# A change to a kernel

A Trainium2 kernel in raw Bass. Each change is traced through the code before it is run; then its result is given, and at the end why.

## The inputs

From the reference program:

~~~python
kernel_name = 'mk_dlrm_tower_d1_rec_r8_1dcc26'
~~~

The reference program's inputs, by name, type and shape:

~~~text
dense_ctx: float32 [512, 16]
ids: int32 [512, 32]
tbl_0: float32 [12500, 256]
tbl_1: float32 [1250, 256]
tbl_2: float32 [12500, 256]
tbl_3: float32 [1000, 256]
tbl_4: float32 [12500, 256]
tbl_5: float32 [1250, 256]
tbl_6: float32 [1250, 256]
tbl_7: float32 [1250, 256]
tbl_8: float32 [1250, 256]
tbl_9: float32 [12500, 256]
tbl_10: float32 [12500, 256]
tbl_11: float32 [1250, 256]
tbl_12: float32 [1000, 256]
tbl_13: float32 [1000, 256]
tbl_14: float32 [1250, 256]
tbl_15: float32 [1250, 256]
tbl_16: float32 [12500, 256]
tbl_17: float32 [12500, 256]
tbl_18: float32 [1250, 256]
tbl_19: float32 [1000, 256]
tbl_20: float32 [12500, 256]
tbl_21: float32 [1250, 256]
tbl_22: float32 [1250, 256]
tbl_23: float32 [1250, 256]
tbl_24: float32 [1000, 256]
tbl_25: float32 [1250, 256]
tbl_26: float32 [1250, 256]
tbl_27: float32 [1250, 256]
tbl_28: float32 [1000, 256]
tbl_29: float32 [1000, 256]
tbl_30: float32 [1000, 256]
tbl_31: float32 [1250, 256]
W_top1: float32 [512, 512]
b_top1: float32 [512]
W_top2: float32 [512, 256]
b_top2: float32 [256]
W_top3: float32 [256, 1]
~~~

## The kernel

This version passes the check below.

~~~python
from contextlib import ExitStack
import concourse.bass as bass
import numpy as np
from concourse import mybir
F32 = mybir.dt.float32
I32 = mybir.dt.int32
ALU = mybir.AluOpType
ACT = mybir.ActivationFunctionType
P = 128
B = 512
F = 32
D = 256
KD = D // P
CTX = 16
H1, H2 = 512, 256
KH1, KH2 = H1 // P, H2 // P
J = P // F
TILES = B // J
UNIT = 8
UNITS = TILES // UNIT
GRAM_PAIRS = TILES // 2
RING = 8
XT_RING = 12
S = F // 2
Q = 4
MM = S // Q
N = 128
WARM = 14
WARM_EARLY = 6
BATCHES = 4
BT = TILES // BATCHES
HOT = (0, 1, 2)
ROUNDS = ((0, 1), (2,))
LAST = BATCHES - 1
HOT_ROWS = (1000, 1000, 1000, 1250)
HF = len(HOT_ROWS)
HOT_FIELD = F - HF
CHUNKS = [-(-r // P) for r in HOT_ROWS]
CHUNK_AT = [sum(CHUNKS[:f]) for f in range(HF)]
MOST = max(CHUNKS)
def chunk_rows(f, c):
    return min(P, HOT_ROWS[f] - P * c)
A = 4
GATHERS = HOT_FIELD // A
FIRST = BT // UNIT * (HOT[-1] + 1)
ORDER = [FIRST] + list(range(FIRST)) + list(range(FIRST + 1, UNITS))
PAIR = []
for u in ORDER:
    b, v = divmod(u, BT // UNIT)
    if b not in HOT:
        PAIR += [(b, UNIT // 2 * v + t) for t in range(UNIT // 2)]
    elif v % 2 == 0:
        PAIR += [(b, v // 2, i) for i in range(GATHERS)]
PAIRS = len(PAIR)
LAST_PAIR = PAIRS - 1
PLAIN = [p for p in range(PAIRS) if PAIR[p][0] not in HOT]
def product_pair(i):
    return UNIT // 2 * ORDER[i // (UNIT // 2)] + i % (UNIT // 2)
def gram_of(p):
    b, t = PAIR[p]
    return next(i for i in range(GRAM_PAIRS) if product_pair(i) == BT // 2 * b + t)
def pairs_before(i):
    b, t = divmod(product_pair(i), BT // 2)
    return PAIR.index((b, t // UNIT, GATHERS - 1) if b in HOT else (b, t)) + 1
APART = 2
RELU1, LAYER2, RELU2, LAYER3, KEEP = 4, 5, 6, 7, 8
SHARE = 24
HOT_FROM = 2
HOT_LIST = [(r, f, k, c) for r in range(len(ROUNDS)) for f in range(HF) for k in range(KD) for c in range(CHUNKS[f])]
SPREAD_AT = (0, 19)
ROUND_FROM = (HOT_FROM, 21)
GRAMS, TURN, HOTS = [], [], []
HOT_BEGINS, HOT_ENDS = {}, {}
TURNED, PAIR_COST = 2, 4
def group(i):
    many = UNIT // 2 if i < UNIT // 2 * (1 + UNITS // BATCHES * len(HOT)) else 2
    return list(range(i, min(i // many * many + many, GRAM_PAIRS)))
def layer_passes(step):
    return sum({LAYER2: 16, LAYER3: 4}.get(step - t, 10 if 0 <= step - t < 4 else 0) for t in TURN)
def round_of(b):
    return next(r for r in range(len(ROUNDS)) if b in ROUNDS[r])
def gram_passes(due):
    return TURNED + PAIR_COST * len(due) if due else 0
def can_multiply(i, step):
    b = product_pair(i) // (BT // 2)
    if b in HOT and HOT_ENDS.get(HF * round_of(b) + HF - 1, step) + 1 >= step:
        return False
    return pairs_before(i) + (step < PAIRS - 12) <= step
for step in range(PAIRS):
    at = sum(map(len, GRAMS))
    due = group(at)
    if (not all(can_multiply(i, step) for i in due) or 4 + gram_passes(due) + layer_passes(step) > SHARE
            or step < PAIRS - 12 and any(len(g) > 2 for g in GRAMS[-1:])):
        due = []
    GRAMS.append(due)
    TURN += [step + APART for i in due if product_pair(i) % (BT // 2) == BT // 2 - 1 and product_pair(i) < GRAM_PAIRS - 1]
    left = HOT_LIST[sum(map(len, HOTS)):]
    free = SHARE - 4 - gram_passes(due) - layer_passes(step)
    HOTS.append([])
    for r, f, k, c in left:
        free -= 2 * len(ROUNDS[r])
        if free < 0 or step < ROUND_FROM[r]:
            break
        HOTS[step].append((r, f, k, c))
        HOT_BEGINS.setdefault(HF * r + f, step)
        if (k, c) == (KD - 1, CHUNKS[f] - 1):
            HOT_ENDS[HF * r + f] = step
ENDED = [[i // 4 for i in GRAMS[step] if i % 4 == 3] for step in range(PAIRS)]
LAST_UNIT = UNITS - 1
HOT_TILES = BT * len(HOT)
CELLS = [(j, q) for j in range(J) for q in range(Q)]
DVE_CELLS, ACT_CELLS = CELLS[:7], CELLS[7:]
LAST_CELLS = [CELLS[:7], CELLS[7:13], CELLS[13:]]
LANE = np.arange(F)[:, None]
SLOT = np.arange(S)[None, :]
TAKES_UPPER = np.where(LANE < S, LANE >= SLOT, LANE - S < SLOT)
def samples(batch):
    return slice(batch * N, (batch + 1) * N)
def dlrm_tower(nc, table, ids, eye, takes_upper, ctx_t, w1z, w1c, b1, w2, b2, w3, y):
    with ExitStack() as stack:
        def sbuf(name, shape, dt=F32):
            return stack.enter_context(nc.sbuf_tensor(name, shape, dt))
        def psum(name, shape):
            return stack.enter_context(nc.psum_tensor(name, shape, F32))
        def sem(name):
            return stack.enter_context(nc.semaphore(name))
        ids_sb = sbuf("ids_sb", [P, B // J + 1], I32)
        row_number = sbuf("row_number", [P, B // J], I32)
        rows = sbuf("rows", [P, RING, D])
        identity = sbuf("identity", [P, P])
        b1_sb = sbuf("b1_sb", [P, KH1])
        b2_sb = sbuf("b2_sb", [P, KH2])
        w3_sb = sbuf("w3_sb", [P, KH2])
        upper_sb = sbuf("upper_sb", [P, UNIT, S], I32)
        row_number_t = sbuf("row_number_t", [P, len(HOT), F], I32)
        hot_number = sbuf("hot_number", [P, len(HOT), J, GATHERS], I32)
        hot_ids = sbuf("hot_ids", [P, HOT_TILES])
        hot_ids_apart = [sbuf(f"hot_ids_apart{r}", [P, J, HF, BT * len(ROUNDS[r])]) for r in range(len(ROUNDS))]
        ones = sbuf("ones", [P, P])
        row_in_chunk = sbuf("row_in_chunk", [P, MOST], I32)
        table_row = sbuf("table_row", [P, MOST])
        hot_table = sbuf("hot_table", [P, sum(CHUNKS), D])
        one_hot = sbuf("one_hot", [P, 2, MOST, len(ROUNDS[0]), J, F])
        hot_xt = sbuf("hot_xt", [P, len(ROUNDS[0]), J, KD, F, F])
        xt = sbuf("xt", [P, XT_RING, 2, KD, P])
        slots = sbuf("slots", [P, 2, UNIT, S])
        z = sbuf("z", [P, MM, B])
        ctx_sb = sbuf("ctx_sb", [P, B])
        w1c_sb = sbuf("w1c_sb", [P, H1])
        w1z_sb = sbuf("w1z_sb", [P, MM, H1])
        w2_sb = sbuf("w2_sb", [P, KH1, H2])
        h1_sb = sbuf("h1_sb", [P, KH1, N])
        h2_sb = sbuf("h2_sb", [P, KH2, N])
        y_sb = sbuf("y_sb", [1, B])
        xt_ps = [psum(f"xt_ps{i}", [P, 2, KD, P]) for i in range(2)]
        gram_ps = [psum(f"gram_ps{i}", [P, 2 * UNIT, F]) for i in range(2)]
        mlp_ps = psum("mlp_ps", [P, 4, N])
        hot_ps = psum("hot_ps", [P, KD, len(ROUNDS[0]) * N])
        spread_ps = psum("spread_ps", [P, 2, J // 2 * HF * BT * len(ROUNDS[0])])
        ids_loaded = sem("ids_loaded")
        identity_loaded = sem("identity_loaded")
        upper_loaded = sem("upper_loaded")
        ctx_loaded = sem("ctx_loaded")
        ctx_cleared = sem("ctx_cleared")
        w1_loaded = sem("w1_loaded")
        b1_loaded = sem("b1_loaded")
        b2_loaded = sem("b2_loaded")
        w3_loaded = sem("w3_loaded")
        w2_loaded = sem("w2_loaded")
        ids_apart = sem("ids_apart")
        ids_spread = sem("ids_spread")
        hot_loaded = [sem(f"hot_table{f}_loaded") for f in range(HF)]
        rows_in_chunk = sem("rows_in_chunk")
        one_hot_ready = sem("one_hot_ready")
        hot_done = sem("hot_fields_done")
        hot_copied = sem("hot_fields_copied")
        turned = sem("row_numbers_turned")
        hot_numbered = sem("hot_numbered")
        numbered = sem("numbered")
        rows_landed = [sem(f"rows_landed{i}") for i in range(RING)]
        transposed = sem("pairs_transposed")
        xt_ready = [sem("xt_even_ready"), sem("xt_odd_ready")]
        last_xt_ready = [sem("xt_126_ready"), sem("xt_127_ready")]
        gram_ready = sem("gram_pairs_ready")
        lower_ready = sem("lower_slots_ready")
        slots_ready = sem("slots_ready")
        z_dve = sem("z_dve")
        z_act = sem("z_act")
        z_pool = sem("z_pool")
        h1_done = sem("h1_done")
        h1_ready = sem("h1_ready")
        h2_done = sem("h2_done")
        h2_ready = sem("h2_ready")
        y_done = sem("y_done")
        y_ready = sem("y_ready")
        y_stored = sem("y_stored")
        def h1_ps(batch, n):
            if batch == LAST and n == 1:
                return xt_ps[1][:, 0, 0, :]
            if batch == LAST and n > 1:
                return spread_ps[:, n - 2, 0:N]
            return mlp_ps[:, n, :]
        def tile_ps(n):
            if n == 2 * PAIRS - 1:
                return hot_ps[:, :, 0:P]
            return xt_ps[n // 2 % 2][:, n % 2]
        last_products = xt_ps[0][:, 1, 0, 0:2 * F].rearrange("p (g f) -> p g f", f=F)
        def product_ps(t):
            if t >= TILES - 2:
                return last_products[:, t % 2, :]
            return gram_ps[ORDER.index(t // UNIT) % 2][:, t % UNIT, :]
        def h2_ps(batch, n):
            if batch == LAST and n == 1:
                return hot_ps[:, 0, 0:N]
            return mlp_ps[:, 2 + n, :]
        def y_ps(batch):
            return mlp_ps[0:1, 0, :]
        def field_ps(r, f):
            if f % 2 == (0 if r == 0 else 1):
                return hot_ps[:, :, 0:N * len(ROUNDS[r])]
            bank = spread_ps[:, 1] if r else mlp_ps[:].rearrange("p h n -> p (h n)")
            return bank[:, 0:KD * N * len(ROUNDS[r])].rearrange("p (k n) -> p k n", k=KD)
        def numbers_ps(r):
            return spread_ps[:, 0:len(ROUNDS[r])].rearrange("p h n -> p (h n)").rearrange(
                "p (j f t) -> p j f t", j=J, f=HF)
        def place_of(b):
            return b - ROUNDS[round_of(b)][0]
        block = stack.enter_context(nc.Block())
        @block.sync
        def _(sp):
            sp.dma_start(ids_sb[:], ids).then_inc(ids_loaded, 16)
            sp.dma_start(identity[:], eye).then_inc(identity_loaded, 16)
            def load_table(f):
                at = table.shape[0] - sum(HOT_ROWS[f:])
                full = HOT_ROWS[f] // P
                held = hot_table[:, CHUNK_AT[f]:CHUNK_AT[f + 1] if f + 1 < HF else sum(CHUNKS), :]
                sp.dma_start(held[:, 0:full, :], table[at:at + P * full, :].rearrange("(c p) d -> p c d", p=P)
                             ).then_inc(hot_loaded[f], 16)
                sp.dma_start(held[0:chunk_rows(f, full), full, :], table[at + P * full:at + HOT_ROWS[f], :]
                             ).then_inc(hot_loaded[f], 16)
            sp.wait_ge(rows_landed[0], 16)
            load_table(0)
            sp.wait_ge(transposed, 2)
            sp.dma_start(upper_sb[:], takes_upper).then_inc(upper_loaded, 16)
            sp.wait_ge(transposed, 3)
            load_table(1)
            sp.wait_ge(transposed, 6)
            load_table(2)
            sp.wait_ge(transposed, 9)
            load_table(3)
            sp.wait_ge(transposed, 12)
            sp.dma_start(w1z_sb[:], w1z).then_inc(w1_loaded, 16)
            sp.wait_ge(ctx_cleared, 1)
            sp.dma_start(ctx_sb[0:CTX, :], ctx_t).then_inc(ctx_loaded, 16)
            sp.dma_start(w1c_sb[0:CTX, :], w1c).then_inc(ctx_loaded, 16)
            sp.dma_start(b1_sb[:], b1).then_inc(b1_loaded, 16)
            sp.dma_start(w2_sb[:], w2.rearrange("(k p) n -> p k n", p=P)).then_inc(w2_loaded, 16)
            sp.dma_start(b2_sb[:], b2).then_inc(b2_loaded, 16)
            sp.dma_start(w3_sb[:], w3).then_inc(w3_loaded, 16)
            sp.wait_ge(y_ready, LAST + 1)
            sp.dma_start(y.rearrange("b o -> o b"), y_sb[:]).then_inc(y_stored, 16)
            sp.wait_ge(y_stored, 16)
        def spread(engine, copy, cells, done, u):
            engine.wait_ge(slots_ready, u + 1 if u < LAST_UNIT else u + 2)
            b, v = divmod(ORDER[u], BT // UNIT)
            for j, q in cells:
                held = slots[F * j:F * j + F, u % 2].rearrange("p g (m q) -> p m g q", q=Q)
                if b in HOT:
                    to = z[F * q:F * q + F, :, samples(b)].rearrange("p m (g j v) -> p m g j v", j=J, v=J)[:, :, :, j, v]
                else:
                    to = z[F * q:F * q + F].rearrange("p m (g j) -> p m g j", j=J)[
                        :, :, UNIT * ORDER[u]:UNIT * (ORDER[u] + 1), j]
                last = copy(to, held[:, :, :, q])
            last.then_inc(done, 1)
        @block.gpsimd
        def _(pool):
            nc.gpsimd.iota(row_in_chunk[:], [[P, MOST]], base=0, channel_multiplier=1).then_inc(rows_in_chunk, 1)
            def gather(n, numbers):
                nc.gpsimd.indirect_dma_start(
                    rows[:, n % RING, :], None, table, bass.IndirectOffsetOnAxis(ap=numbers, axis=0),
                ).then_inc(rows_landed[n % RING], 16)
            for p in range(PAIRS):
                if p == 0 or p == PLAIN[UNIT // 2]:
                    pool.wait_ge(numbered, 1 if p == 0 else 3)
                if p >= RING // 2:
                    pool.wait_ge(transposed, p - RING // 2 + 1)
                b = PAIR[p][0]
                if b in HOT and PAIR[p][1:] == (0, 0):
                    pool.wait_ge(hot_numbered, HOT.index(b) + 1)
                for n in range(2):
                    if b in HOT:
                        v, i = PAIR[p][1:]
                        gather(2 * p + n, hot_number[:, HOT.index(b), 2 * v + n, i:i + 1])
                    else:
                        t = BT * b + 2 * PAIR[p][1] + n
                        gather(2 * p + n, row_number[:, t:t + 1])
            pool.wait_ge(transposed, PAIRS + 1)
            spread(pool, nc.gpsimd.tensor_copy, DVE_CELLS, z_pool, LAST_UNIT - 1)
            spread(pool, nc.gpsimd.tensor_copy, LAST_CELLS[2], z_pool, LAST_UNIT)
        def copy_pair(engine, copy, p):
            engine.wait_ge(transposed, p + 1)
            if PAIR[p][0] in HOT:
                b, v, i = PAIR[p]
                if round_of(b):
                    engine.wait_ge(gram_ready, UNIT // 2 * (ORDER.index(2 * v + 1) + 1))
                to = hot_xt[:, place_of(b), 2 * v:2 * v + 2, :, :, A * i:A * (i + 1)].rearrange("p j k s a -> p (j k) a s")
                held = xt_ps[p % 2][:].rearrange("p n k (a s) -> p (n k) a s", a=A)
                copy(to, held).then_inc(xt_ready[p % 2], 1)
                return
            place = PLAIN.index(p)
            if place >= XT_RING:
                engine.wait_ge(gram_ready, gram_of(PLAIN[place - XT_RING]) + 1)
            copy(xt[:, place % XT_RING], xt_ps[p % 2][:]).then_inc(xt_ready[p % 2], 1)
        LAST_PLACE = len(PLAIN) - 1
        def copy_last(engine, copy, i):
            engine.wait_ge(gram_ready, gram_of(PLAIN[LAST_PLACE - XT_RING]) + 1)
            engine.wait_ge(transposed, LAST_PAIR + 1 + i)
            copy(xt[:, LAST_PLACE % XT_RING, i], tile_ps(2 * LAST_PAIR + i)).then_inc(last_xt_ready[i], 1)
        ALL, FIRST_SIX, LAST_TWO = slice(0, UNIT), slice(0, UNIT - 2), slice(UNIT - 2, UNIT)
        @block.vector
        def _(dve):
            def take(u, tiles, products, pairs, part):
                dve.wait_ge(gram_ready, pairs)
                if u >= 2:
                    dve.wait_ge(z_dve, u - 1)
                    dve.wait_ge(z_act, u - 1)
                nc.vector.tensor_copy(slots[:, u % 2, tiles, :], products[:, :, 0:S]).then_inc(lower_ready, 1)
                dve.wait_ge(upper_loaded, 16)
                dve.wait_ge(lower_ready, part)
                nc.vector.copy_predicated(slots[:, u % 2, tiles, :], upper_sb[:, tiles, :],
                                          products[:, :, S:F]).then_inc(slots_ready, 1)
            def relu2(batch, n):
                dve.wait_ge(b2_loaded, 16)
                dve.wait_ge(h2_done, batch * KH2 + (n + 1 if batch == LAST else KH2))
                nc.vector.tensor_scalar(h2_sb[:, n, 0:N], h2_ps(batch, n), b2_sb[:, n:n + 1], 0.0,
                                        ALU.add, ALU.max).then_inc(h2_ready, 1)
            def keep_y(batch):
                dve.wait_ge(y_done, batch + 1)
                nc.vector.tensor_copy(y_sb[0:1, samples(batch)], y_ps(batch)).then_inc(y_ready, 1)
            def unit(u):
                take(u, ALL, gram_ps[u % 2][:, ALL], UNIT // 2 * (u + 1), u + 1)
                if u < LAST_UNIT - 1:
                    spread(dve, nc.vector.tensor_copy, DVE_CELLS, z_dve, u)
            dve.wait_ge(ids_loaded, 16)
            def number(tiles):
                some = ids_sb[:, tiles]
                nc.vector.tensor_tensor(row_number[:, tiles], some, ids_sb[:, TILES:TILES + 1].broadcast_to(some.shape),
                                        ALU.add).then_inc(numbered, 1)
            number(slice(UNIT * FIRST, UNIT * (FIRST + 1)))
            number(slice(0, UNIT * FIRST))
            nc.vector.memset(ones[:], 1.0)
            nc.vector.tensor_copy(hot_ids[:], ids_sb[:, BT * HOT[0]:BT * (HOT[-1] + 1)]).then_inc(ids_apart, 1)
            dve.wait_ge(identity_loaded, 16)
            dve.wait_ge(ids_apart, 1)
            own = identity[:].rearrange("p (j f) -> p j f", j=J)[:, :, HOT_FIELD:F]
            def set_apart(r):
                to = hot_ids_apart[r]
                held = hot_ids[:, BT * ROUNDS[r][0]:BT * (ROUNDS[r][-1] + 1)]
                nc.vector.tensor_tensor(to[:], held[:, None, None, :].broadcast_to(to.shape),
                                        own[:, :, :, None].broadcast_to(to.shape), ALU.mult).then_inc(ids_apart, 1)
            set_apart(0)
            dve.wait_ge(rows_in_chunk, 1)
            nc.vector.tensor_copy(table_row[:], row_in_chunk[:]).then_inc(ids_apart, 1)
            dve.wait_ge(numbered, 2)
            for h, b in enumerate(HOT):
                nc.vector.transpose(row_number_t[:, h, :], row_number[:, BT * b:BT * (b + 1)]).then_inc(turned, 1)
            def number_hot(h):
                dve.wait_ge(turned, h + 1)
                for a in range(A):
                    for j in range(J):
                        done = nc.vector.tensor_copy(hot_number[F * a:F * a + F, h, j, :],
                                                     row_number_t[F * j:F * j + F, h, a:HOT_FIELD:A])
                done.then_inc(hot_numbered, 1)
            number_hot(0)
            def mark(n):
                r, f = divmod(n, HF)
                c = CHUNKS[f]
                if f == 0:
                    dve.wait_ge(ids_spread, r + 1)
                if n == 0:
                    dve.wait_ge(ids_apart, 3)
                if n >= 2:
                    dve.wait_ge(hot_done, n - 1)
                for h in range(len(ROUNDS[r])):
                    to = one_hot[:, f % 2, 0:c, h]
                    numbers = numbers_ps(r)[:, :, f, BT * h:BT * (h + 1)]
                    done = nc.vector.tensor_tensor(to, numbers[:, None].broadcast_to(to.shape),
                                                   table_row[:, 0:c, None, None].broadcast_to(to.shape), ALU.is_equal)
                done.then_inc(one_hot_ready, 1)
            for p in range(LAST_PAIR):
                if p % 2 == 0:
                    copy_pair(dve, nc.vector.tensor_copy, p)
                for u in ENDED[p]:
                    unit(u)
                if p == UNIT:
                    number_hot(1)
                if p == 2 * UNIT:
                    number_hot(2)
                if p == UNIT + 4:
                    set_apart(1)
                    number(slice(UNIT * (FIRST + 1), TILES))
                    nc.vector.memset(ctx_sb[:], 0.0)
                    nc.vector.memset(w1c_sb[:], 0.0).then_inc(ctx_cleared, 1)
                for field in HOT_BEGINS:
                    if p == (ROUND_FROM[field // HF] - 2 if field % HF < 2 else HOT_ENDS[field - 2] + 1):
                        mark(field)
                for batch in range(LAST):
                    if p == TURN[batch] + RELU2:
                        for n in range(KH2):
                            relu2(batch, n)
                    if p == TURN[batch] + KEEP:
                        keep_y(batch)
            copy_last(dve, nc.vector.tensor_copy, 1)
            for batch in range(LAST):
                if TURN[batch] + KEEP >= LAST_PAIR:
                    keep_y(batch)
            take(LAST_UNIT, FIRST_SIX, gram_ps[LAST_UNIT % 2][:, FIRST_SIX], GRAM_PAIRS - 1, UNITS)
            take(LAST_UNIT, LAST_TWO, last_products, GRAM_PAIRS, UNITS + 1)
            spread(dve, nc.vector.tensor_copy, LAST_CELLS[0], z_dve, LAST_UNIT)
            for n in range(KH2):
                relu2(LAST, n)
            keep_y(LAST)
        @block.scalar
        def _(act):
            def relu1(batch, n):
                act.wait_ge(b1_loaded, 16)
                act.wait_ge(h1_done, batch * KH1 + (n + 1 if batch == LAST else KH1))
                nc.scalar.activation(h1_sb[:, n, 0:N], h1_ps(batch, n), ACT.Relu,
                                     bias=b1_sb[:, n:n + 1]).then_inc(h1_ready, 1)
            def copy_hot(r, f):
                act.wait_ge(hot_done, HF * r + f + 1)
                if r and f == 0:
                    act.wait_ge(gram_ready, UNIT // 2 * (ORDER.index(BT // UNIT - 1) + 1))
                nc.scalar.copy(hot_xt[:, 0:len(ROUNDS[r]), :, :, :, HOT_FIELD + f].rearrange("p h j k s -> p (h j) k s"),
                               field_ps(r, f).rearrange("p k (g s) -> p g k s", s=F)).then_inc(hot_copied, 1)
            for p in range(LAST_PAIR):
                if p % 2 == 1:
                    copy_pair(act, nc.scalar.copy, p)
                for field in HOT_ENDS:
                    if p == HOT_ENDS[field] + 1:
                        copy_hot(*divmod(field, HF))
                for u in ENDED[p - 1] if p else []:
                    spread(act, nc.scalar.copy, ACT_CELLS, z_act, u)
                for batch in range(LAST):
                    if p == TURN[batch] + RELU1:
                        for n in range(KH1):
                            relu1(batch, n)
            copy_last(act, nc.scalar.copy, 0)
            spread(act, nc.scalar.copy, LAST_CELLS[1], z_act, LAST_UNIT)
            for n in range(KH1):
                relu1(LAST, n)
        @block.tensor
        def _(pe):
            def transpose(n):
                pe.wait_ge(rows_landed[n % RING], 16 * (n // RING + 1))
                for k in range(KD):
                    done = nc.tensor.transpose(tile_ps(n)[:, k, :], rows[:, n % RING, k * P:(k + 1) * P], identity[:])
                return done
            def transposes(p):
                if p >= 2:
                    pe.wait_ge(xt_ready[p % 2], p // 2)
                transpose(2 * p)
                transpose(2 * p + 1).then_inc(transposed, 1)
            def product(t):
                b, rest = divmod(t, BT)
                for k in range(KD):
                    if b in HOT:
                        v, g = divmod(rest, UNIT)
                        x = hot_xt[:, place_of(b), v, k, J * g:J * (g + 1), :].rearrange("p s f -> p (s f)")
                    else:
                        x = xt[:, PLAIN.index(PAIR.index((b, rest // 2))) % XT_RING, t % 2, k, :]
                    for j in range(J):
                        own = x[:, F * j:F * j + F]
                        done = nc.tensor.matmul(product_ps(t)[F * j:F * j + F, :], own, own,
                                                start=(k == 0), stop=(k == KD - 1))
                return done
            def hot(r, f, k, c):
                if k == 0 and c == 0:
                    pe.wait_ge(hot_loaded[f], 32)
                    pe.wait_ge(one_hot_ready, HF * r + f + 1)
                    if HF * r + f >= 2:
                        pe.wait_ge(hot_copied, HF * r + f - 1)
                rows_held = chunk_rows(f, c)
                done = nc.tensor.matmul(field_ps(r, f)[:, k, :],
                                        hot_table[0:rows_held, CHUNK_AT[f] + c, k * P:(k + 1) * P],
                                        one_hot[0:rows_held, f % 2, c, 0:len(ROUNDS[r])].rearrange("p h j s -> p (h j s)"),
                                        start=(c == 0), stop=(c == CHUNKS[f] - 1))
                if k == KD - 1 and c == CHUNKS[f] - 1:
                    done.then_inc(hot_done, 1)
            def spread_ids(r):
                if r == 0:
                    pe.wait_ge(ids_apart, 2)
                else:
                    pe.wait_ge(ids_apart, 4)
                    pe.wait_ge(one_hot_ready, HF * r)
                per_bank = J // len(ROUNDS[r])
                for h in range(len(ROUNDS[r])):
                    done = nc.tensor.matmul(spread_ps[:, h], ones[:],
                                            hot_ids_apart[r][:, per_bank * h:per_bank * (h + 1)].rearrange("p j f t -> p (j f t)"),
                                            start=True, stop=True)
                done.then_inc(ids_spread, 1)
            def gram(i):
                u, q = i // 4, product_pair(i)
                last = pairs_before(i) - 1
                if q // (BT // 2) in HOT:
                    if q % 4 == 0:
                        pe.wait_ge(xt_ready[0], last // 2 + 1)
                        pe.wait_ge(xt_ready[1], (last + 1) // 2)
                        pe.wait_ge(hot_copied, HF * (round_of(q // (BT // 2)) + 1))
                else:
                    pe.wait_ge(xt_ready[last % 2], last // 2 + 1)
                if i % 4 == 0 and u >= 2:
                    pe.wait_ge(slots_ready, u - 1)
                product(2 * q)
                product(2 * q + 1).then_inc(gram_ready, 1)
            def last_gram():
                pe.wait_ge(last_xt_ready[0], 1)
                product(TILES - 2)
                pe.wait_ge(last_xt_ready[1], 1)
                product(TILES - 1).then_inc(gram_ready, 1)
            def context(batch, n):
                pe.wait_ge(ctx_loaded, 32)
                if n == 0:
                    if batch:
                        pe.wait_ge(y_ready, batch)
                    else:
                        pe.wait_ge(hot_copied, HF)
                nc.tensor.matmul(h1_ps(batch, n), w1c_sb[:, n * P:(n + 1) * P], ctx_sb[:, samples(batch)],
                                 start=True, stop=False)
            def z_complete(batch):
                pe.wait_ge(w1_loaded, 16)
                units = max(map(ORDER.index, range(BT // UNIT * batch, BT // UNIT * (batch + 1)))) + 1
                pe.wait_ge(z_dve, units - (batch == LAST))
                pe.wait_ge(z_act, units)
                if batch == LAST:
                    pe.wait_ge(z_pool, 2)
            def layer1(batch, n):
                for m in range(MM):
                    done = nc.tensor.matmul(h1_ps(batch, n), w1z_sb[:, m, n * P:(n + 1) * P], z[:, m, samples(batch)],
                                            start=False, stop=(m == MM - 1))
                done.then_inc(h1_done, 1)
            def layer2(batch, n, chunks):
                pe.wait_ge(w2_loaded, 16)
                for k in chunks:
                    pe.wait_ge(h1_ready, batch * KH1 + (k + 1))
                    last = nc.tensor.matmul(h2_ps(batch, n), w2_sb[:, k, n * P:(n + 1) * P],
                                            h1_sb[:, k, 0:N], start=(k == 0), stop=(k == KH1 - 1))
                    if k == KH1 - 1:
                        last.then_inc(h2_done, 1)
            def layer3(batch):
                pe.wait_ge(w3_loaded, 16)
                for k in range(KH2):
                    pe.wait_ge(h2_ready, batch * KH2 + (k + 1 if batch == LAST else KH2))
                    last = nc.tensor.matmul(y_ps(batch), w3_sb[:, k:k + 1], h2_sb[:, k, 0:N], start=(k == 0),
                                            stop=(k == KH2 - 1))
                last.then_inc(y_done, 1)
            pe.wait_ge(identity_loaded, 16)
            for _ in range(WARM_EARLY):
                nc.tensor.transpose(hot_ps[:, 1, 0:N], identity[:], identity[:])
            for p in range(LAST_PAIR):
                transposes(p)
                for r in range(len(ROUNDS)):
                    if p == SPREAD_AT[r]:
                        spread_ids(r)
                for i in GRAMS[p]:
                    gram(i)
                for batch in range(LAST):
                    n = p - TURN[batch]
                    if 0 <= n < KH1:
                        if n == 0:
                            z_complete(batch)
                        context(batch, n)
                        layer1(batch, n)
                    if n == LAYER2:
                        pe.wait_ge(h1_ready, batch * KH1 + KH1)
                        for i in range(KH2):
                            layer2(batch, i, range(KH1))
                    if n == LAYER3:
                        layer3(batch)
                for r, f, k, c in HOTS[p]:
                    hot(r, f, k, c)
            pe.wait_ge(xt_ready[1], LAST_PAIR // 2)
            transpose(2 * LAST_PAIR).then_inc(transposed, 1)
            for i in range(sum(map(len, GRAMS[:LAST_PAIR])), GRAM_PAIRS - 1):
                gram(i)
            pe.wait_ge(hot_copied, HF * len(ROUNDS))
            transpose(2 * LAST_PAIR + 1).then_inc(transposed, 1)
            last_gram()
            pe.wait_ge(last_xt_ready[0], 1)
            pe.wait_ge(last_xt_ready[1], 1)
            pe.wait_ge(one_hot_ready, HF * len(ROUNDS))
            pe.wait_ge(hot_copied, HF * len(ROUNDS))
            for n in range(KH1):
                context(LAST, n)
            for _ in range(WARM):
                nc.tensor.transpose(hot_ps[:, 1, 0:N], identity[:], identity[:])
            z_complete(LAST)
            layer1(LAST, 0)
            for k in range(KH1):
                if k + 1 < KH1:
                    layer1(LAST, k + 1)
                for n in range(KH2):
                    layer2(LAST, n, [k])
            layer3(LAST)
def kernel(**inputs):
    import concourse.bacc as bacc
    from concourse.bass_utils import run_bass_kernel_spmd
    tables = [np.asarray(inputs[f"tbl_{f}"]) for f in range(F)]
    first_row = np.concatenate([[0], np.cumsum([t.shape[0] for t in tables])[:-1]]).astype(np.int32)
    w1 = np.asarray(inputs["W_top1"])
    pair_row = np.zeros((F, F), np.int64)
    pair_row[np.triu_indices(F, k=1)] = np.arange(F * (F - 1) // 2)
    w1z = np.zeros((P, MM, H1), w1.dtype)
    for lane in range(F):
        for slot in range(S):
            other = slot + S * int(TAKES_UPPER[lane, slot])
            if lane != other and not (lane >= S and other == lane - S):
                w1z[F * (slot % Q) + lane, slot // Q] = w1[pair_row[min(lane, other), max(lane, other)]]
    arrays = {
        "table": np.concatenate(tables),
        "ids": np.concatenate([np.asarray(inputs["ids"]).reshape(B // J, P).T, np.tile(first_row, J)[:, None]], axis=1),
        "eye": np.eye(P, dtype=np.float32),
        "takes_upper": np.repeat(np.tile(TAKES_UPPER.astype(np.int32), (J, 1))[:, None, :], UNIT, axis=1),
        "ctx_t": np.ascontiguousarray(np.asarray(inputs["dense_ctx"]).T),
        "w1z": w1z,
        "w1c": np.ascontiguousarray(w1[F * (F - 1) // 2:]),
        "b1": np.ascontiguousarray(np.asarray(inputs["b_top1"]).reshape(KH1, P).T),
        "w2": np.asarray(inputs["W_top2"]),
        "b2": np.ascontiguousarray(np.asarray(inputs["b_top2"]).reshape(KH2, P).T),
        "w3": np.ascontiguousarray(np.asarray(inputs["W_top3"]).reshape(KH2, P).T),
    }
    nc = bacc.Bacc("TRN2", target_bir_lowering=False, num_devices=1)
    drams = [nc.dram_tensor(f"in_{name}", a.shape, mybir.dt.from_np(a.dtype), kind="ExternalInput").ap()
             for name, a in arrays.items()]
    y = nc.dram_tensor("out_y", (B, 1), F32, kind="ExternalOutput").ap()
    dlrm_tower(nc, *drams, y)
    result = run_bass_kernel_spmd(nc, [{f"in_{name}": a for name, a in arrays.items()}], core_ids=[0])
    return result.results[0]["out_y"]
~~~

## The check

Each version is built for the chip and then run in the instruction-level simulator with its race detector on. The run must end, and the outputs must be finite and agree with the reference within bounds. A version can fail by a data race, a semaphore race, a deadlock, NaN or inf, wrong values, a read of memory that it has not written, or a refusal by the build. The simulator fills memory that was never written with NaN and refuses most reads of bytes that still belong to an earlier tile.

## Change 1, to the kernel above

~~~diff
--- before.py
+++ after.py
@@ -64,14 +64,14 @@
     return PAIR.index((b, t // UNIT, GATHERS - 1) if b in HOT else (b, t)) + 1
 APART = 2
 RELU1, LAYER2, RELU2, LAYER3, KEEP = 4, 5, 6, 7, 8
-SHARE = 24
+SHARE = 22
 HOT_FROM = 2
 HOT_LIST = [(r, f, k, c) for r in range(len(ROUNDS)) for f in range(HF) for k in range(KD) for c in range(CHUNKS[f])]
 SPREAD_AT = (0, 19)
 ROUND_FROM = (HOT_FROM, 21)
 GRAMS, TURN, HOTS = [], [], []
 HOT_BEGINS, HOT_ENDS = {}, {}
-TURNED, PAIR_COST = 2, 4
+TURNED, PAIR_COST = 2, 3
 def group(i):
     many = UNIT // 2 if i < UNIT // 2 * (1 + UNITS // BATCHES * len(HOT)) else 2
     return list(range(i, min(i // many * many + many, GRAM_PAIRS)))
~~~

### Trace

1. The diff has two value changes. `SHARE = 22` lowers the passes allowed per step. `TURNED, PAIR_COST = 2, 3` lowers the counted cost of a gram pair. Both feed the loop that builds `GRAMS`, `TURN`, `HOTS`, `HOT_BEGINS` and `HOT_ENDS`. They therefore move the PE order and many triggers on DVE and ACT. No buffer, shape or semaphore is edited.

2. Constants. UNITS=16, GRAM_PAIRS=64, CHUNKS=[8,8,8,10], ORDER=[12,0..11,13,14,15], PAIRS=58. `pairs_before` is 1..4 for grams 0..3, 11 for grams 4..11 and 18 for grams 12..19. Each round of `HOT_LIST` has 16+16+16+20=68 items. A group of four now costs 2+12=14 passes, so 4+14=18 fits in 22. With a group, 4 passes stay free; without one, 18. A round-0 item costs 4 and a round-1 item costs 2.

3. Round 0 by hand. Steps 2, 3, 4 place 4 items each (12). Step 5 issues grams 0..3, as 4+1<=5, and one item (13). Steps 6..18 place 4 each (65). Step 19 places the last 3. The ends are HOT_ENDS[0]=6, [1]=10, [2]=14, [3]=19.

4. Does the later round-0 end collide with `SPREAD_AT` step 19? `spread_ids(1)` waits `one_hot_ready` 4. `mark(3)` runs at DVE p=HOT_ENDS[1]+1=11 and waits `hot_done` 2, which PE step 10 gives, so this is met. `mark(5)` at DVE p=19 waits `hot_done` 4, given at the end of PE step 19. Of the copies, `transposes(19)` there needs only ACT's pair 17, so DVE stalls briefly and goes on.

5. Round-0 copies: `copy_hot` runs at ACT p=7, 11, 15, 20. Field 2 starts at PE step 10 and needs `hot_copied` 1. Field 3 starts at step 14 and needs 2. Both copies come from earlier ACT positions.

6. Batch-0 grams need a step of at least HOT_ENDS[3]+2=21, and no group may follow a group before step 46. Step 21 issues grams 4..7, step 23 issues 8..11, step 25 issues 12..15, step 27 issues 16..19. Layer passes are zero until TURN[0]=29.

7. Round-1 items, running total: step 21 places 2 (2), step 22 places 9 (11), step 23 places 2 (13), step 24 places 9 (22), step 25 places 2 (24), step 26 places 9 (33). Field 0 ends with item 16, at step 24, so HOT_ENDS[4]=24. Field 1 is items 17..32. Item 33, the ninth of step 26, is `(1, 2, 0, 0)`.

8. ACT side. At p=HOT_ENDS[4]+1=25, `copy_pair(25)` runs first, then `copy_hot(1, 0)`. For `r and f == 0` it executes `act.wait_ge(gram_ready, UNIT // 2 * (ORDER.index(BT // UNIT - 1) + 1))`. ORDER.index(3)=4, so the value is 20. After PE step 25 `gram_ready` stands at 16. The twentieth increment comes from gram 19, which PE issues in step 27.

9. Can PE reach step 27? `transposes(26)` needs pair 24 from DVE, and nothing shown holds it. Among the hot items of step 26, item 33 starts a field, so `hot` executes `pe.wait_ge(hot_copied, HF * r + f - 1)`, which is 4+2-1=5. Its `one_hot_ready` wait for 7 is met by `mark(6)` at DVE p=25, which needs `hot_done` 5 from step 24.

10. Who raises `hot_copied` to 5? Only `copy_hot`. Round 0 gives 4, and the fifth is `copy_hot(1, 0)`, parked on `gram_ready` 20. `gram_ready` rises only in `gram` and `last_gram`, both on PE's own stream, and grams 16..19 lie after step 26. PE waits for ACT and ACT waits for PE.

11. Does the same count close under the old constants? Round 0 ended at step 16, so groups ran at 18, 20, 22, 24. Field 0 of round 1 ended at step 23 and item 33 fell in step 26, after gram 19 at step 24. The cycle was open there.

12. Remaining places: the bank and slot waits follow counted semaphores, not step numbers. `slots_ready` 3 for unit 4 comes from DVE p=23, and no unordered access shows before step 26.

13. Weighing: the cycle of steps 8 to 10 depends on no timing, because both waits sit in fixed streams. The forecast is a hang, with PE in step 26 on `hot_copied` and ACT at p=25 on `gram_ready`.

Verdict before the run: it deadlocks (chance of passing: 3 in 100).

### Result

The version deadlocked.

~~~text
DeadlockException: Deadlock detected!
simulate(): machine quiescent with 21 timeline(s) still parked — deadlock:
  core 0 I-1809: parked on SemWait { wait: SyncWait { sync_type: semaphore, id: 119, ant_name: Some("hot_fields_copied"), wait_mode: sem_ge_imm, wait_value: Some(5), wait_reg: None }, receive_overhead_ns: 29 }
  core 0 I-301: parked on SemWait { wait: SyncWait { sync_type: semaphore, id: 131, ant_name: Some("pairs_transposed"), wait_mode: sem_ge_imm, wait_value: Some(28), wait_reg: None }, receive_overhead_ns: 8 }
[cut]
~~~

## Trying a fix

Steps 8 to 10 found it: I-1809 is PE's `hot_fields_copied` 5 at step 26. I-301, `pairs_transposed` 28, likely Pool's gather 31, only follows. The repair must put gram 19 earlier, and gram 51 by step 47, or `layer3(2)` is never issued: spacing the groups delays both.

~~~diff
--- before.py
+++ after.py
@@ -90,6 +90,5 @@
     at = sum(map(len, GRAMS))
     due = group(at)
-    if (not all(can_multiply(i, step) for i in due) or 4 + gram_passes(due) + layer_passes(step) > SHARE
-            or step < PAIRS - 12 and any(len(g) > 2 for g in GRAMS[-1:])):
+    if not all(can_multiply(i, step) for i in due) or 4 + gram_passes(due) + layer_passes(step) > SHARE:
         due = []
     GRAMS.append(due)
~~~

Grams 4..19 now run in steps 21 to 24, `(1, 0)` ends at step 25 and `(1, 2, 0, 0)` falls in step 29, after the copy at ACT p=26. `TURN` becomes 26, 36, 49, so `layer3(2)` fits at step 56. The new risk is groups in adjacent steps; counted waits on `slots_ready`, `z_dve` and `z_act` still guard both buffers, and each producer comes earlier in its stream. A slip in the recounted schedule is the remaining danger. Chance of passing: 91 in 100.

The patched version passed the check.

The pass shows that both new values, `SHARE = 22` and `PAIR_COST` 3, can stay once the gap is dropped; the patched version was not run on a chip. The patch cures the fault and gives up only the gap between groups. "The repair must put gram 19 earlier" is false: item 33 could instead start later, by `ROUND_FROM`, if gram 51 still came by step 47. Naming Pool for I-301 was an inference. No run reached the missing `layer3(2)`.

## Why change 1 failed

A wait cannot depend on a later instruction of its own stream, directly or through another engine; this follows from the code's fixed streams. Before the change, gram 19 in step 24 lay ahead of item 33 in step 26, and that order alone protected these lines.

A second rule lay behind it, found by recounting and reached by no run: every layer stage is issued only if its step is in `range(LAST_PAIR)`, so at most 56. `LAYER3` is 7, so `TURN[2]` may be at most 49. With groups spaced at 21, 23, 25 and 27, the later ones fall at 33, 35, 37 and 39, then 45, 47, 48 and 49. `TURN` becomes 29, 41, 51, `layer3(2)` would belong to step 58, and `keep_y(2)` would wait for `y_done` 3 without end. Moving round 1 later alone would have met that.

The Trainium skill's page on debugging hangs lists unsatisfiable semaphore waits as a cause, so a chip would hang too.

The trace in hindsight. The forecast was right. Steps 7 to 10 decided it, and they hold: item 33 in step 26, the wait for `hot_copied` 5, and the missing gram 19. ACT's wait on `gram_ready` 20 is not in the printed lines, but it follows from the code.

The result settles step 9's doubt, since PE did reach the `hot_copied` wait. Step 12 looked no further than step 26, and so the trace missed that `TURN[2]` would be too late for `layer3(2)`. The patched version passed with the group spacing removed, which supports the ordering by counted semaphores that step 12 relied on, for its own schedule.

To carry over. When a change to budget constants reshapes a generated schedule, recompute the step of each producer and consumer to the end of the loop. Check that no engine's wait needs an increment which, through another engine, depends on a later instruction of its own stream, and that every stage still falls inside the loop that issues it.
